# A change to a kernel

A Trainium2 kernel in raw Bass. Each change is traced through the code before it is run; then its result is given, and at the end why.

## The inputs

From the reference program:

~~~python
kernel_name = 'mk_gps_d1_gnn_r8_6ba634'
~~~

The reference program's inputs, by name, type and shape:

~~~text
x: float32 [6250, 256]
src: int32 [200000]
dst: int32 [200000]
L0_gnn_W_l: float32 [256, 256]
L0_gnn_b_l: float32 [256]
L0_gnn_W_r: float32 [256, 256]
L0_gnn_W_ln: float32 [256, 256]
L0_mix_w_qkv: float32 [256, 768]
L0_mix_b_qkv: float32 [768]
L0_mix_kln_g: float32 [32]
L0_mix_kln_b: float32 [32]
L0_mix_vln_g: float32 [32]
L0_mix_vln_b: float32 [32]
L0_mix_w1: float32 [256, 256]
L0_mix_b1: float32 [256]
L0_mix_w2: float32 [256, 256]
L0_mix_b2: float32 [256]
L0_ffn_Wr: float32 [256, 8]
L0_ffn_W1s: float32 [256, 1024]
L0_ffn_b1s: float32 [1024]
L0_ffn_W2s: float32 [1024, 256]
L0_ffn_b2s: float32 [256]
L0_ffn_W1p: float32 [8, 256, 1024]
L0_ffn_b1p: float32 [8, 1024]
L0_ffn_W2p: float32 [8, 1024, 256]
L0_ffn_b2p: float32 [8, 256]
~~~

## The kernel

This version passes the check below. Parts that the changes do not touch are left out, as marked.

~~~python
import concourse.bass as bass
from concourse import mybir
from contextlib import ExitStack
F32 = mybir.dt.float32
I16 = mybir.dt.int16
I32 = mybir.dt.int32
U32 = mybir.dt.uint32
ALU = mybir.AluOpType
ACT = mybir.ActivationFunctionType
AX = mybir.AxisListType.X
RMAX = bass.bass_isa.ReduceOp.max
IND = bass.IndirectOffsetOnAxis
ds = bass.ds
P = 128
NODES, D = 6250, 256
EDGES = 200000
NT = -(-NODES // P)
NP = NT * P
KD = D // P
U = 6
RING = 4
KT = 7
KI = -(-NT // KT)
NKV = NT
SLOT = ((0, 1), (2, 3), (4, 5), (6,))
assert KI * KT == NT
NI = -(-EDGES // (P * U * RING))
# ... lines 28 to 34 stand in the diff
KF = F // P
E, TOPK = 8, 2
AHEAD = 2
PADROWS = NP + P
AREA = NP + P
SLOTS = E * AREA + P
BOTH = 2 * P
LAG = -(-(E * (BOTH - 1) + 1) // (TOPK * P))
PICK = LAG + 1
FIRST = PICK + 1
TILES = NT - 1
HOLD = TILES - 1
GO = HOLD + 3
# ... lines 48 to 65 left out
Q = U // 2
# ... lines 67 to 69 left out
class Plan:
    def __init__(self, eng, **parts):
        self.eng, self.parts = eng, parts
        self.n, self.p, self.q, self.i, self.now, self.touched = (
            eng.alloc_register(n) for n in ("step", "tile", "second", "singles", "now", "touched"))
        self.last_pair, self.open, self.single = (eng.alloc_register(n) for n in ("last_pair", "open", "single"))
        for r, v in ((self.n, 0), (self.p, 0), (self.q, 1), (self.i, 0),
                     (self.last_pair, GO - 1), (self.open, OPEN), (self.single, SINGLE)):
            eng.reg_mov(r, v)
        self.until = {}
        for name, spans in parts.items():
            self.until[name] = eng.alloc_register(f"until_{name}")
            eng.reg_mov(self.until[name], spans[0][1] if spans[0][0] == 0 else 0)
    def look(self, touched):
        self.eng.reg_mov(self.touched, touched)
        self.eng.reg_mov(self.now, BLANK)
        with self.eng.If_lt(self.n, self.touched):
            self.eng.reg_mov(self.now, self.n)
    def rest(self):
        return self.eng.Fori(self.eng.snap(self.n, min_val=0, max_val=TOTAL), TOTAL)
    def left(self):
        self.eng.reg_mov(self.now, self.n)
# ... lines 92 to 98 left out
    def tile(self):
        return self.eng.snap(self.p, min_val=0, max_val=NT - 1)
    def behind(self):
        return self.eng.snap(self.q, min_val=1, max_val=NT)
    def part(self):
        return self.eng.snap(self.i, min_val=0, max_val=STEPS // EACH - 1)
    def start(self, marks):
        for name, spans in self.parts.items():
            for at, end in spans:
                if at in marks:
                    with self.eng.If_eq(self.n, at):
                        self.eng.reg_mov(self.until[name], end)
    def advance(self):
# ... lines 112 to 119 left out
        with eng.If_lt(self.last_pair, self.n):
            self.start((GO, CLOSE))
            with eng.If_eq(self.n, BLANK):
                eng.reg_mov(self.n, OPEN)
# ... lines 124 to 135 left out
class Word:
    def __init__(self, eng, row, most, name="word"):
        self.eng, self.row, self.most = eng, row, most
        self.word = eng.alloc_register(name)
    def look_up(self, it):
        self.eng.reg_mov(self.word, self.eng.value_load(self.row[:, ds(NI - it, 1)], min_val=0, max_val=self.most))
    def now(self):
        return self.eng.snap(self.word, min_val=0, max_val=self.most)
class Own:
    def __init__(self, eng, sem, ready):
        self.eng, self.sem, self.ready = eng, sem, ready
        self.done = eng.alloc_register("own_done")
        eng.reg_mov(self.done, 0)
# ... lines 149 to 160 left out
def gps_layer(nc, x, idx, dst, wl, bl, wr, wln, wkv, bkv, wq, bq, kvg, kvb, w1, b1, w2, b2, wrt,
# ... lines 162 to 164 left out
    with ctx:
        def sb(name, shape, dt=F32):
            return ctx.enter_context(nc.sbuf_tensor(name, shape, dt))
# ... lines 168 to 203 left out
        region = sb("region", [P, NT * D + RING * U * RW])
        x_s = region[:, 0:NT * D].rearrange("p (t d) -> p t d", d=D)
        ring = [region[:, NT * D + b * U * RW:][:, 0:U * RW].rearrange("p (u d) -> p u d", d=RW) for b in range(RING)]
        at = 0
        w1p_s, w2p_s = [], []
        for h in range(2):
            w1p_s.append(region[:, at:at + KD * F].rearrange("p (k f) -> p k f", f=F))
            w2p_s.append(region[:, at + KD * F:at + 2 * KD * F].rearrange("p (j d) -> p j d", d=D))
            at += 2 * KD * F
        hid2_s = region[:, at:at + 2 * F].rearrange("p (j t) -> p j t", t=BOTH)
        at += 2 * F
        b2p_s = region[:, at:at + E * D].rearrange("p (e d) -> p e d", d=D)
        b1p_s = region[:, at + E * D:at + E * (D + KF)].rearrange("p (e j) -> p e j", j=KF)
        assert at + E * (D + KF) <= NT * D
        late = sb("late", [P, NT * RW])
        agg_s = late[:, :].rearrange("p (t d) -> p t d", d=RW)
        dst_s = sb("dst_s", [P, (NG + 2) * U], I16)
        row_s = sb("row_s", [P, (NG + 2) * U], mybir.dt.uint8)
        node_s = sb("node_s", [P, NG + 2])
# ... lines 223 to 229 stand in the diff
        part_s = sb("part_s", [P, RW])
        NS = NG + 2
        span_s = sb("span_s", [1, 2 * NS], I32)
        word_s = sb("word_s", [1, 3, NI + 1], I32)
        hot_flat = onehot[:, :, :].rearrange("p a b -> p (a b)")
        tile_i = hot_flat[:, 0:2 * NS].bitcast(I32)
        xg_s = [late[:, (1 + h) * RW:][:, 0:RW] for h in range(2)]
        yg_s = [late[:, (3 + k) * RW:][:, 0:D] for k in range(EACH)]
        gb2_s = [late[:, (3 + EACH + h) * RW:][:, 0:D] for h in range(2)]
        tick_s = [late[0:1, (5 + EACH) * RW + h * KF:][:, 0:KF] for h in range(4)]
        pad_s = late[:, (6 + EACH) * RW:(7 + EACH) * RW]
        stok_s = [sb(f"stok_s{k}", [P, 1], I32) for k in range(EACH)]
# ... lines 242 to 246 left out
        stok2_s = sb("stok2_s", [P, 2], I32)
        next2_s = sb("next2_s", [P, 2], I32)
        gate2_s = sb("gate2_s", [P, 2])
        pick_s = sb("pick_s", [1, 2], I32)
        pad_i = sb("pad_i", [1, E], I32)
# ... lines 252 to 256 left out
        dst32_s = flat[:, 0:(NG + 2) * U].bitcast(I32)
        node_i = flat[:, (NG + 2) * U:(NG + 2) * U + NS].bitcast(I32)
        rel_s = flat[:, 0:(NG + 2) * U]
# ... lines 260 to 265 left out
        list_rows = down_flat[0:1, 2 * Q * NS:2 * Q * NS + 4 * NI]
# ... lines 267 to 296 left out
        posi_s = sb("posi_s", [P, TOPK], I32)
# ... lines 298 to 301 left out
        tabi_s = late[0:1, tab_at + 4 * LIST:tab_at + 7 * LIST].bitcast(I32).rearrange("p (a b) -> p a b", b=LIST)
        tab_at += 7 * LIST
        own_up, own_down = [w1p_s[0], w1p_s[1]], [w2p_s[0], w2p_s[1]]
        for h in range(2):
            own_up.append(late[:, tab_at:tab_at + KD * F].rearrange("p (k f) -> p k f", f=F))
            own_down.append(late[:, tab_at + KD * F:tab_at + 2 * KD * F].rearrange("p (j d) -> p j d", d=D))
# ... lines 308 to 312 left out
        nti_s = sb("nti_s", [1, 2, E], I32)
# ... lines 314 to 319 left out
        p_h = [pb(f"p_h{i}", [P, 4, P]) for i in range(2)]
        p_y = pb("p_y", [P, 2, D])
        p_kv = [(p_a[:, :, :].rearrange("p a b -> p (a b)"), p_c[:, :, :].rearrange("p a b -> p (a b)"),
                 p_h[0][:, :, :].rearrange("p a b -> p (a b)"), p_h[1][:, :, :].rearrange("p a b -> p (a b)"))[i % 4]
                for i in range(NT)]
        p_win, p_place = p_agg0[0:QW, 0:RW], p_agg1[:, 0:RW]
        p_mix, p_gnn = (p_a[:, i:i + 2, :].rearrange("p a b -> p (a b)") for i in (0, 2))
        HALF = KF // 2
        up_bank = (p_h[0], p_h[1], p_a)
        h_wide = [up_bank[j // 2 % 3][:, j % 2 * 2:j % 2 * 2 + 2, :].rearrange("p a b -> p (a b)") for j in range(KF)]
        h_one = [p_h[j // HALF][:, j % HALF, :] for j in range(KF)]
        y_bank = (p_y[:, 0, :], p_mix)
# ... lines 332 to 338 stand in the diff
            pick taken rows rin rb dt dtc dh dgl dy dyg dw1 dw2
            bp w1p0 w1p1 w2p0 w2p1 pads tok0 tok1 bias0 bias1 xg0 xg1 yt ytc yh ygl yy yg0 yg1 yg2 yg3 scat
            lu0 lu1 lu2 lu3 ld0 ld1 ld2 ld3 lh lgl ly lacc""".split()
        S = {n: sem(f"s_{n}") for n in names}
        s_row = [sem(f"s_row{b}") for b in range(RING)]
        block = ctx.enter_context(nc.Block())
        def rows(ap, t, n=P):
            return ap[ds(t * n, n), :]
        def at_group(it, b):
# ... lines 348 to 353 stand in the diff
                 (wkv_s[:, :, :], wkv), (bkv_s[:, :], bkv)]
        loads_late = [(triu_s[:, :], triu), (eoff_s[:, :], eoff), (wl_s[:, :, :], wl),
                      (wr_s[:, :, :], wr), (wln_s[:, :, :], wln), (bl_s[:, :], bl),
                      (wq_s[:, :, :], wq), (bq_s[:, :], bq), (kvg_s[:, :], kvg),
                      (kvb_s[:, :], kvb), (w1_s[:, :, :], w1), (b1_s[:, :], b1), (w2_s[:, :, :], w2),
                      (b2_s[:, :], b2), (wrt_s[:, :, :], wrt), (b1s_s[:, :], b1s),
                      (b2s_s[:, :], b2s), (hmask_s[:, :, :], hmask)]
        for i, of in enumerate((kvg, kvb)):
            for r in range(P // HC):
                loads_late.append((kcol_s[r * HC:(r + 1) * HC, i:i + 1], of[0:1, 0:HC].rearrange("o d -> d o")))
        WLATE = 16 * len(loads_late)
        WTS = 16 * len(loads)
        @block.sync
        def _(sp):
            for c in range(NT // XCH):
                sp.dma_start(x_s[:, c * XCH:(c + 1) * XCH, :],
                             x[c * XCH * P:(c + 1) * XCH * P, :].rearrange("(t p) d -> p t d", p=P)
# ... lines 371 to 377 stand in the diff
            sp.dma_start(out[NP:NP + P // 2, :], zero_s[0:P // 2, :]).then_inc(S["ost"], 16)
            sp.wait_ge(S["xnst"], 16 * (NT // XCH))
            for to, of in loads_late:
                sp.dma_start(to, of).then_inc(S["wlate"], 16)
            sp.wait_ge(S["span"], 2)
# ... lines 383 to 388 stand in the diff
            e_r, o_r, picks = (sp.alloc_register(n) for n in ("expert", "first_row", "picks"))
            for r in (e_r, o_r, picks):
                sp.reg_mov(r, 0)
            plan = Plan(sp, first=FIRSTS, second=SECONDS, pick=PICKING)
            def look_up_pick():
                sp.reg_add(picks, picks, 1)
                sp.wait_ge(S["const"], 3)
                sp.wait_ge(S["pick"], picks)
                sp.reg_mov(e_r, sp.value_load(pick_s[0:1, 0:1], min_val=0, max_val=E - 1))
                sp.reg_mov(o_r, sp.value_load(pick_s[0:1, 1:2], min_val=0, max_val=SLOTS - BOTH))
                sp.sem_inc(S["taken"], 1)
            def load_pair():
                e = sp.snap(e_r, min_val=0, max_val=E - 1)
                o = sp.snap(o_r, min_val=0, max_val=SLOTS - BOTH)
                d = sp.snap(picks, min_val=1, max_val=PAIRS)
# ... lines 404 to 407 left out
                sp.dma_start(rows2_s[:, :, :], slot_d[ds(o, BOTH), :].rearrange("(h p) w -> p h w", p=P)
                             ).then_inc(S["rows"], 16)
                sp.wait_ge(S["dh"], d * KF)
                sp.dma_start(w1p_s[0], w1p[ds(e, 1), :, :].squeeze(0).rearrange("(k p) f -> p k f", p=P)
                             ).then_inc(S["dw1"], 16)
                sp.wait_ge(S["dy"], d)
                sp.dma_start(w2p_s[0], w2p[ds(e, 1), :, :].squeeze(0).rearrange("(j p) d -> p j d", p=P)
                             ).then_inc(S["dw2"], 16)
            def node(it):
                p, q = plan.tile(), plan.behind()
                with plan.during("first"):
                    sp.wait_ge(S["x2"], p + 1)
                    sp.dma_start(xr_s[:, :], rows(x, at_tile(p))).then_inc(S["xr"], 16)
                    sp.dma_start(xnr_s[:, :], rows(xn_d, at_tile(p))).then_inc(S["xnr"], 16)
# ... lines 422 to 424 left out
                with plan.during("second"):
                    sp.wait_ge(S["o"], q + 1)
                    sp.dma_start(rows(out, q * -1 + NT), o_s[:, :]).then_inc(S["ost"], 16)
                with plan.opening():
                    opening()
            flag, turned = sp.alloc_register("flag"), sp.alloc_register("turned")
            def load_weights(h, s):
                e = sp.value_load(tabi_s[0:1, 0, ds(s, 1)], min_val=0, max_val=E - 1)
                return (lambda: sp.dma_start(w1p_s[1 - h], w1p[ds(e, 1), :, :].squeeze(0).rearrange("(k p) f -> p k f", p=P)
                                             ).then_inc(S[f"w1p{h}"], 16),
                        lambda: sp.dma_start(w2p_s[1 - h], w2p[ds(e, 1), :, :].squeeze(0).rearrange("(j p) d -> p j d", p=P)
                                             ).then_inc(S[f"w2p{h}"], 16))
            def load_rows(h, s):
                o = sp.value_load(tabi_s[0:1, 1, ds(s, 1)], min_val=0, max_val=SLOTS - P)
                sp.dma_start(xg_s[h], slot_d[ds(o, P), :]).then_inc(S[f"xg{h}"], 16)
# ... lines 440 to 445 left out
            def opening():
                sp.wait_ge(S["padi"], 1)
                for e in range(E):
                    o = sp.value_load(pad_i[0:1, e:e + 1], min_val=0, max_val=SLOTS - P)
                    sp.dma_start(slot_d[ds(o, P), :], pad_s).then_inc(S["pads"], 16)
# ... lines 451 to 468 left out
            def single(i, k):
                h = k % 2
                s, n = i * EACH + k, i * (EACH // 2) + k // 2
                o = sp.value_load(tabi_s[0:1, 1, ds(s + AHEAD, 1)], min_val=0, max_val=SLOTS - P)
                same = sp.value_load(tabi_s[0:1, 2, ds(s + AHEAD, 1)], min_val=0, max_val=1)
                sp.reg_mov(turned, sp.snap(s + 1))
# ... lines 475 to 477 left out
                sp.dma_start(xg_s[h], slot_d[ds(o, P), :]).then_inc(S[f"xg{h}"], 16)
                sp.reg_mov(flag, same)
# ... lines 480 to 488 left out
                    sp.wait_ge(S["yy"], s + 1)
                    sp.dma_start(tick_s[2 + h], w1p[0, 0:1, 0:KF]).then_inc(S[f"w2p{h}"], 16)
            def step(it):
                with plan.singles():
                    i = plan.part()
                    for k in range(EACH):
                        single(i, k)
                with sp.Else():
                    node(it)
            sp.wait_ge(S["c1"], 1)
            word = Word(sp, word_s[0:1, 0, :], WIDE * (TOTAL + 1) - 1)
            word.look_up(KI)
# ... lines 501 to 506 stand in the diff
                with plan.left():
                    step(None)
                    plan.advance()
            for h in range(2):
                sp.wait_ge(S[f"w1p{h}"], 16 * (STEPS // 2 + 1))
                sp.wait_ge(S[f"w2p{h}"], 16 * (STEPS // 2 + 1))
                sp.wait_ge(S[f"xg{h}"], 16 * (STEPS // 2 + 1))
            sp.wait_ge(S["yh"], STEPS * KF + HALF)
            sp.wait_ge(S["yy"], STEPS)
            for e in (2, 3):
                for load in own_weights(e):
                    load()
# ... lines 519 to 528 left out
        def _(pool):
            nc.gpsimd.memset(ones_s[:, :], 1.0).then_inc(S["const"], 1)
            nc.gpsimd.memset(eps_s[:, :], EPS)
            nc.gpsimd.memset(zero_s[:, :], 0.0).then_inc(S["const"], 1)
            for b in range(PADG):
                nc.gpsimd.memset(ring[b][:, :, 0:D], 0.0)
            for b in range(RING):
                last = nc.gpsimd.memset(ring[b][:, :, D:RW], 1.0)
            last.then_inc(S["const"], 1)
            pool.wait_ge(S["const"], 3)
            for i in (2, 3):
                pool.dma_start(out[NP + i * P // 4:NP + (i + 1) * P // 4, :], zero_s[0:P // 4, :]
                               ).then_inc(S["scat"], 16)
                pool.dma_start(slot_d[SLOTS - P + i:SLOTS - P + i + 1, 0:D], zero_s[0:1, :]).then_inc(S["sc"], 16)
            pool.wait_ge(S["ext"], 1)
            nc.gpsimd.partition_all_reduce(extr_s[:, :], ext_s[:, :], P, RMAX).then_inc(S["extr"], 1)
# ... lines 545 to 550 stand in the diff
                pool.wait_ge(S["pass_"], group)
                for u in range(U):
                    pool.indirect_dma_start(
                        out=ring[b][:, u, 0:D], out_offset=None, in_=xn_d,
                        in_offset=IND(ap=idx_s[:, b, u:u + 1], axis=0)).then_inc(s_row[b], 16)
                pool.reg_add(group, group, 1)
            for b in range(PADG, RING):
                gather_edges(b)
            with pool.Fori(1, KI) as it:
                for b in range(RING):
                    gather_edges(b)
            spread = pool.alloc_register("spread")
# ... lines 563 to 569 left out
            def add_pair(h):
                pool.wait_ge(S["const"], 3)
                pool.wait_ge(S["dyg"], pairs)
                pool.wait_ge(S["scat"], added)
# ... lines 574 to 576 left out
            def add_single(k):
                pool.wait_ge(S["const"], 3)
                pool.wait_ge(S[f"yg{k}"], units)
                pool.wait_ge(S["scat"], added)
# ... lines 581 to 583 left out
                pool.reg_add(added, added, 16)
            def step(gather):
                for b in range(RING):
# ... lines 587 to 593 left out
                    if b == 2:
                        with plan.during("spread"):
                            scatter_slots()
                        with plan.during("add"):
                            add_pair(1)
                            pool.reg_add(added, added, 32)
# ... lines 600 to 604 left out
            pool.reg_mov(spread, 1)
            pool.wait_ge(S["span"], 2)
            word = Word(pool, word_s[0:1, 0, :], WIDE * (TOTAL + 1) - 1)
            word.look_up(KI)
            pairs, units, added, stored = (pool.alloc_register(n) for n in ("pairs", "units", "added", "stored"))
            pool.reg_mov(pairs, 1)
            pool.reg_mov(units, 2)
            pool.reg_mov(added, 32)
            pool.reg_mov(stored, 16 * (FIRST - 2))
            plan = Plan(pool, first=FIRSTS, second=SECONDS, add=ADDING, spread=SPREADING)
            with pool.Fori(KI, NI) as it:
                plan.look(word.now() >> RING)
# ... lines 617 to 631 left out
        def _(act):
# ... lines 633 to 677 left out
            for n in ("tc", "relu", "g1"):
                act.sem_inc(S[n], 1)
            act.sem_inc(S["gl"], KF)
            act.sem_inc(S["xfp"], 1)
            pairs = act.alloc_register("pairs")
            act.reg_mov(pairs, 0)
            plan = Plan(act, first=FIRSTS, second=SECONDS, pair=PAIRING, pick=PICKING)
            def pair(at, between):
                act.reg_add(pairs, pairs, 1)
                k = act.snap(pairs, min_val=1, max_val=PAIRS)
                act.wait_ge(S["rb"], k)
                for j in range(KF):
                    if j == at:
# ... lines 691 to 695 left out
            def copy_pair():
                act.wait_ge(S["dt"], act.snap(pairs, min_val=0, max_val=PAIRS - 1) + 2)
# ... lines 698 to 779 left out
            def step(it):
                with plan.singles():
                    if it is not None:
                        word.look_up(it + 1)
                    i = plan.part()
# ... lines 785 to 792 left out
            word.look_up(KI)
            with act.Fori(KI, NI) as it:
                plan.look(word.now() >> RING)
# ... lines 796 to 814 left out
        def _(dve):
            V = nc.vector
            own = Own(dve, S["own_dve"], (S["const"], 3))
            for n in ("x2", "o", "pos", "pay", "rin", "taken", "dyg", "yg0", "yg1", "yg2", "yg3"):
                dve.sem_inc(S[n], 1)
            def layer_norm(c):
# ... lines 821 to 827 left out
                V.tensor_scalar(ve_s[:, 0:XCH], mv_s[:, :, 1:2].squeeze(2), EPS, None, ALU.add).then_inc(S["ve"], 1)
                dve.wait_ge(S["sd"], c + 1)
                own.step(V.reciprocal(rs_s[:, 0:XCH], sd_s[:, 0:XCH]))
                V.scalar_tensor_tensor(out=nb_s[:, :], in0=mv_s[:, :, 0:1].squeeze(2), scalar=-1.0, in1=rs_s[:, 0:XCH],
# ... lines 832 to 834 left out
                    i = V.tensor_scalar(xj, xj, mv_s[:, j, 0:1], rs_s[:, j:j + 1], ALU.subtract, ALU.mult)
                i.then_inc(S["xn"], 1)
            by_group = dst_s[:, :].rearrange("p (g u) -> p g u", u=U)
            paired = by_group.rearrange("p g (j r) -> p g j r", r=2)
            def extents():
                dve.wait_ge(S["dstin"], 16)
                def pads_first(to):
                    V.tensor_copy(to[:, 0:2 * U], dst32_s[:, NG * U:])
                    return V.tensor_copy(to[:, 2 * U:], dst32_s[:, 0:NG * U])
                own.step(pads_first(dst_s))
                most, least = (ext_s[:, i * Q * NS:(i + 1) * Q * NS].rearrange("p (g j) -> p g j", j=Q) for i in range(2))
                for to, op in ((most, ALU.max), (least, ALU.min)):
# ... lines 847 to 854 stand in the diff
                    extents()
            dve.wait_ge(S["wts"], WTS)
            dve.wait_ge(S["extr"], 1)
            most, neg = (extr_s[:, i * Q * NS:(i + 1) * Q * NS].rearrange("p (g j) -> p g j", j=Q) for i in range(2))
            V.tensor_reduce(gmax_s, most, AX, ALU.max)
            V.tensor_reduce(gneg_s, neg, AX, ALU.max)
            own.step(V.tensor_tensor(span4_s, most, neg, ALU.add))
            V.tensor_copy(tile_i[:, 0:NS], gmax_s)
            V.tensor_scalar(tile_i[:, NS:], gneg_s, -1.0, None, ALU.mult)
            own.step(V.tensor_reduce(wide_s, span4_s, AX, ALU.max))
            V.tensor_scalar(span_s[0:1, :], tile_i[0:1, :], 7, None, ALU.arith_shift_right).then_inc(S["span"], 1)
            dve.sem_inc(S["added"], 1)
            dve.sem_inc(S["part"], 1)
# ... lines 868 to 872 left out
            touch, other, word, spare_s = (list_rows[:, i * NI:(i + 1) * NI] for i in range(4))
            def group_of(row, b):
                return row[0:1, RING + 1 - b:][:, 0:RING * (NI - 1) + 1:RING]
            wide_f = wide_s[0:1, :]
            dve.wait_ge(S["span"], 1)
            own.step(V.tensor_reduce(touch, span_s[0:1, 2:NS].rearrange("p (i b) -> p i b", b=RING), AX, ALU.max))
            n = 1
            while n < NI:
                V.tensor_tensor(other[:, n:NI], touch[:, n:NI], touch[:, 0:NI - n], ALU.max)
# ... lines 882 to 888 left out
            def pack(row, total, spare, terms):
                terms = [(group_of(source, b + shift), float(first * base ** b))
                         for source, shift, first, base in terms for b in range(RING)]
                for i, (part, factor) in enumerate(terms):
                    to = word_s[:, row, 1:] if i == len(terms) - 1 else spare
                    own.step(V.scalar_tensor_tensor(out=to, in0=part, scalar=factor, in1=total,
# ... lines 895 to 914 left out
            for j in range(Q):
                q = slice(j * WIN, (j + 1) * WIN)
                last = V.tensor_scalar(node_i[q, 0:NS], neg[q, :, j:j + 1].squeeze(2), -1.0, rcol_s[q, :],
# ... lines 918 to 921 left out
            dve.sem_inc(S["rel"], 1)
            xq = dve.alloc_register("extra_dve")
            dve.reg_mov(xq, 1)
            dve.wait_ge(S["span"], 2)
            dve.wait_ge(S["aggz"], 1)
            def hot(g, t):
                return V.scalar_tensor_tensor(out=onehot[:, :, :],
                                              in0=dst_s[:, ds(g * U, U)].unsqueeze(2).to_broadcast([P, U, P]),
                                              scalar=tcol_s[:, ds(t, 1)],
                                              in1=iota_s[:, :].unsqueeze(1).to_broadcast([P, U, P]),
                                              op0=ALU.subtract, op1=ALU.is_equal)
            def window(g, b):
                V.tensor_tensor(winhot[:, b % 2, :, :], row_s[:, ds(g * U, U)].unsqueeze(2).to_broadcast([P, U, WIN]),
                                iota_s[:, 0:WIN].unsqueeze(1).to_broadcast([P, U, WIN]), ALU.is_equal)
                V.tensor_scalar(placehot[0:QW, b % 2, :], iota_s[0:QW, :], node_s[0:QW, ds(g, 1)], None, ALU.is_equal
                                ).then_inc(S["oneh"], 1)
            def add(t):
                a = agg_s[:, ds(t, 1), :]
                return V.tensor_tensor(a, a, p_place.unsqueeze(1), ALU.add)
            wide = dve.alloc_register("wide_dve")
            several = [dve.alloc_register(f"several{i}") for i in range(2)]
            last_r = dve.alloc_register("last_tile")
            word = Word(dve, word_s[0:1, 1, :], SEVERAL * (TOTAL + 1) - 1)
            tiles = Word(dve, word_s[0:1, 2, :], 64 ** RING - 1, "last_tiles")
# ... lines 946 to 948 left out
            def begin(it):
                bits = word.now()
                return it, bits >> (2 * RING), bits, tiles.now(), [dve.snap(last_r, min_val=0, max_val=NT - 1)]
            def extra(g, hi):
                lo = dve.value_load(span_s[0:1, ds(g + NS, 1)], min_val=0, max_val=NT - 1)
                with dve.Fori(lo, dve.snap(hi + 1)) as t:
                    t = dve.snap(t, min_val=0, max_val=NT - 1)
                    hot(g, t).then_inc(S["xoneh"], 1)
                    dve.wait_ge(S["const"], 3)
                    dve.wait_ge(S["xpass"], xq)
                    own.step(add(t))
                    dve.reg_add(xq, xq, 1)
            def state(edges, b):
                it, _, bits, tiles, last = edges
                dve.reg_mov(several[b % 2], (bits >> (RING + b - 1)) & 1)
                last.append(dve.snap((tiles >> (6 * (b - 1))) & 63).with_bounds(min_val=0, max_val=NT - 1))
                if b == RING:
                    dve.reg_mov(last_r, last[b])
            def narrow(edges, b):
                window(at_group(edges[0], b), b)
            def prepare_rest(edges, b):
                g = at_group(edges[0], b)
                dve.reg_mov(wide, (edges[2] >> (b - 1)) & 1)
                with dve.If_eq(wide, 1):
                    extra(g, edges[4][b])
            def keep_part(edges, b):
# ... lines 975 to 982 stand in the diff
                mixed = at_group(it, b)
                def ready():
                    dve.wait_ge(S["const"], 3)
                    dve.wait_ge(S["placed"], g + 1)
                    dve.wait_ge(S["added"], g + 1)
                with dve.If_eq(several[b % 2], 0):
                    ready()
                    add(last[b]).then_inc(S["added"], 1)
                with dve.Else():
                    ready()
                    a = agg_s[:, ds(last[b], 1), :].squeeze(1)
                    V.scalar_tensor_tensor(out=a, in0=p_place, scalar=upper_s[:, ds(mixed, 1)], in1=a,
                                           op0=ALU.mult, op1=ALU.add)
                    own.step(V.tensor_scalar(lower_s[:, 0:1], upper_s[:, ds(mixed, 1)], -1.0, 1.0, ALU.mult, ALU.add))
                    t = dve.snap(last[b] - 1).with_bounds(min_val=0, max_val=NT - 1)
                    a = agg_s[:, ds(t, 1), :].squeeze(1)
                    V.scalar_tensor_tensor(out=a, in0=p_place, scalar=lower_s[:, 0:1], in1=a,
                                           op0=ALU.mult, op1=ALU.add).then_inc(S["added"], 1)
# ... lines 1001 to 1025 left out
            hi = dve.value_load(span_s[0:1, start:start + 1], min_val=0, max_val=NT - 1)
            dve.reg_mov(last_r, hi)
            extra(start, hi)
            dve.reg_mov(several[0], 0)
# ... lines 1030 to 1032 left out
            def kv_iteration(it):
                edges = begin(it)
                state(edges, 1)
                for b in range(RING):
                    keep_part(edges, b)
                    next_rows(it + 1, b)
                    for j in SLOT[b]:
                        m = KT * it + j
                        if m:
                            scale(m - 1)
                        squares(m)
                        if j == SLOT[b][0]:
                            finish(edges, b)
                            if b == RING - 2:
                                look_up(it + 1)
                            if b < RING - 1:
# ... lines 1049 to 1054 stand in the diff
            scale(NT - 1)
            own.step(V.tensor_scalar(base_s[:, :], iota_s[:, 0:E], float(AREA), None, ALU.mult))
            pend, best, onef, cur, rows_f, was = (pickf_s[:, i, :] for i in range(6))
            own.step(V.tensor_copy(cur, base_s[0:1, :]), True)
            pairs, picks, e_next, e_now = (dve.alloc_register(n) for n in ("pairs", "picks", "expert_next", "expert_now"))
            for r, v in ((pairs, 0), (picks, 0), (e_next, 0), (e_now, 0)):
                dve.reg_mov(r, v)
            plan = Plan(dve, first=FIRSTS, second=SECONDS, pair=PAIRING, pick=PICKING)
            def pair_in():
                dve.reg_add(pairs, pairs, 1)
                dve.reg_mov(e_now, e_next)
                k = dve.snap(pairs, min_val=1, max_val=PAIRS)
                dve.wait_ge(S["const"], 3)
                dve.wait_ge(S["rows"], 16 * k)
                dve.wait_ge(S["dyg"], k)
                V.tensor_copy(next2_s[:, :], rows2_s[:, :, D:D + 1].squeeze(2).bitcast(I32))
                own.step(V.tensor_copy(gate2_s[:, :], rows2_s[:, :, D + 1:RW].squeeze(2)))
                dve.sem_inc(S["rin"], 1)
            def next_bias():
                e = dve.snap(e_next, min_val=0, max_val=E - 1)
                dve.wait_ge(S["const"], 3)
                dve.wait_ge(S["bp"], 32)
                V.tensor_copy(b1_h[0][:, :], b1p_s[:, ds(e, 1), :].squeeze(1)).then_inc(S["rb"], 1)
            def pick():
                dve.reg_add(picks, picks, 1)
                k = dve.snap(picks, min_val=1, max_val=PAIRS)
# ... lines 1081 to 1092 left out
                dve.sem_inc(S["pick"], 1)
                dve.reg_mov(e_next, dve.value_load(pick_s[0:1, 0:1], min_val=0, max_val=E - 1))
            def pair_out():
                k = dve.snap(pairs, min_val=1, max_val=PAIRS)
                e = dve.snap(e_now, min_val=0, max_val=E - 1)
# ... lines 1098 to 1101 left out
                for h in range(2):
                    i = V.tensor_tensor(yg2_s[:, h, :], p_y[:, h, :], b2p_s[:, ds(e, 1), :].squeeze(1), ALU.add)
# ... lines 1104 to 1117 left out
            dve.sem_inc(S["kvc"], 1)
# ... lines 1119 to 1141 left out
            at = p_t[:, :, :].rearrange("p (c a) b -> p c (a b)", c=KD)
            dve.wait_ge(S["at"], 1)
            for c, a in enumerate((mean_s, t1_s)):
                o = 1 - c
                last = V.tensor_copy(a[:, o * P:(o + 1) * P], at[:, c, o * P:(o + 1) * P])
                last = V.tensor_tensor(a[:, c * P:(c + 1) * P], at[:, c, c * P:(c + 1) * P], id_s[:, :], ALU.add)
# ... lines 1148 to 1151 left out
            def mean(p, edges):
                t = at_tile(p)
                dve.wait_ge(S["added"], NG + 1 if edges is None else RING * edges[0] + 1)
                own.step(V.tensor_scalar(c_s[:, 0:1], agg_s[:, ds(t, 1), D:D + 1].squeeze(1), 1.0, None, ALU.max))
                own.step(V.reciprocal(c_s[:, 1:2], c_s[:, 0:1]))
                V.tensor_scalar(mean_s[:, :], agg_s[:, ds(t, 1), 0:D].squeeze(1), c_s[:, 1:2], None, ALU.mult
# ... lines 1158 to 1176 left out
            def payload(p):
# ... lines 1178 to 1182 left out
                V.tensor_scalar(xfp_s[:, :, D:D + 1].squeeze(2).bitcast(I32), tcol_s[:, NT:NT + 1].to_broadcast([P, TOPK]),
                                tcol_s[:, ds(p * -1 + NT, 1)], None, ALU.add)
# ... lines 1185 to 1214 left out
            def padding():
                own.step(V.memset(pad_s, 0.0))
                own.step(V.tensor_scalar(pad_s[:, D:D + 1].bitcast(I32), tcol_s[:, NT:NT + 1], float(NP), None, ALU.add))
                V.tensor_copy(pad_i[:, :], base_s[0:1, :]).then_inc(S["padi"], 1)
            def tables():
# ... lines 1220 to 1237 left out
                expert, before, row = (tabf_s[:, i, :] for i in range(3))
# ... lines 1239 to 1241 left out
                own.step(V.scalar_tensor_tensor(out=row, in0=before, scalar=float(P), in1=row, op0=ALU.mult, op1=ALU.add))
                own.step(V.tensor_scalar(row, row, cur[:, 0:1], -float(SLOTS - P), ALU.add, ALU.add))
                own.step(V.tensor_scalar(before, step_no, last[:, E - 1:E], None, ALU.is_lt))
                own.step(V.tensor_tensor(row, row, before, ALU.mult))
                V.tensor_scalar(tabi_s[:, 1, :], row, float(SLOTS - P), None, ALU.add).then_inc(S["tab"], 1)
            def rows_in(h, s, n, free, count):
# ... lines 1248 to 1250 left out
                e = dve.value_load(tabi_s[0:1, 0, ds(s, 1)], min_val=0, max_val=E - 1)
                own.step(V.tensor_copy(gate_s[h][:, :], xg_s[h][:, D + 1:RW]), True)
                own.step(V.tensor_scalar(gb2_s[h], b2p_s[:, ds(e, 1), :].squeeze(1), gate_s[h][:, :], None, ALU.mult),
                         True)
                V.tensor_copy(b1_h[h][:, :], b1p_s[:, ds(e, 1), :].squeeze(1)).then_inc(S[f"bias{h}"], 1)
# ... lines 1256 to 1261 left out
            def single(k):
                i, h = plan.part(), k % 2
# ... lines 1264 to 1267 left out
                V.tensor_copy(stok_s[k][:, :], xg_s[h][:, D:D + 1].bitcast(I32)).then_inc(S[f"tok{h}"], 1)
# ... lines 1269 to 1313 left out
            def iteration(edges):
# ... lines 1315 to 1324 left out
                next_rows(edges[0] + 1, 1)
# ... lines 1326 to 1332 left out
                next_rows(edges[0] + 1, 2)
                unit(2)
                finish(edges, 2)
                look_up(edges[0] + 1)
                state(edges, 4)
                narrow(edges, 4)
                prepare_rest(edges, 3)
                keep_part(edges, 3)
                next_rows(edges[0] + 1, 3)
                unit(3)
                finish(edges, 3)
                narrow(edges, RING + 1)
                prepare_rest(edges, 4)
                finish_node()
# ... lines 1347 to 1358 stand in the diff
            with plan.rest():
                with plan.left():
                    late_step()
                    plan.advance()
            mean(TILES, None)
            gnn_mix(TILES)
            normalise(TILES)
            choose(NT)
            dve.wait_ge(S["ex"], NT + 1)
            own.step(V.tensor_scalar(rv_s[:, 4:5], rv_s[:, 1:2], 1.0, None, ALU.add))
            own.step(V.reciprocal(rv_s[:, 5:6], rv_s[:, 4:5]))
            own.step(V.tensor_tensor(rv_s[:, 4:5], rv_s[:, 5:6], rv_s[:, 1:2], ALU.mult))
# ... lines 1371 to 1389 left out
        def _(pe):
            mm = nc.tensor.matmul
            pe.sem_inc(S["pass_"], RING)
# ... lines 1393 to 1395 left out
            xq = pe.alloc_register("extra_pe")
            pe.reg_mov(xq, 1)
            wide = pe.alloc_register("wide_pe")
            def sums(b):
                for u in range(U):
                    m = mm(p_place, onehot[:, u, :], ring[b][:, u, :], start=u == 0, stop=u == U - 1)
# ... lines 1402 to 1410 left out
            def begin(it):
                bits = word.now()
                return it, bits >> RING, bits
            def aggregate(edges, b):
                it, _, bits = edges
                g = RING * it + b
                pe.reg_mov(wide, (bits >> b) & 1)
                if not isinstance(it, int) or rounds(it, b):
                    pe.wait_ge(s_row[b], 16 * U * rounds(it, b))
                with pe.If_eq(wide, 1):
                    hi = pe.value_load(span_s[0:1, ds(at_group(it, b), 1)], min_val=0, max_val=NT - 1)
                    lo = pe.value_load(span_s[0:1, ds(at_group(it, b) + NS, 1)], min_val=0, max_val=NT - 1)
                    with pe.Fori(lo, pe.snap(hi + 1)):
                        pe.wait_ge(S["const"], 3)
                        pe.wait_ge(S["added"], g + 1)
                        pe.wait_ge(S["xoneh"], xq)
                        sums(b).then_inc(S["xpass"], 1)
                        pe.reg_add(xq, xq, 1)
                pe.wait_ge(S["oneh"], g + 1)
                pe.wait_ge(S["part"], g + 1)
                window_sums(b).then_inc(S["pass_"], 1)
                if b == 0:
                    word.look_up(it + 1)
            def place(edges, b):
                g = RING * edges[0] + b
                pe.wait_ge(S["part"], g + 2)
                pe.wait_ge(S["added"], g + 1)
                mm(p_place, placehot[0:QW, b % 2, :], part_s[0:QW, :], start=True, stop=True).then_inc(S["placed"], 1)
            def transpose(to, of):
                return nc.tensor.transpose(to, of, id_s[:, :])
# ... lines 1441 to 1465 left out
            def kv_iteration(it):
                edges = begin(it)
                for b in range(RING):
# ... lines 1469 to 1482 left out
            for it in range(KI):
# ... lines 1484 to 1497 left out
            m.then_inc(S["at"], 1)
# ... lines 1499 to 1502 left out
            at = (mean_s, t1_s)
            for c in range(KD):
                for k in range(KD):
                    mm(p_h[0][:, 2 * c:2 * c + 2, :].rearrange("p a b -> p (a b)"), at[k][:, c * P:(c + 1) * P], w1_s[:, k, :],
# ... lines 1507 to 1513 left out
            for n in ("mix2", "y", "dt", "dy"):
                pe.sem_inc(S[n], 1)
            pe.sem_inc(S["h"], KF)
            pe.sem_inc(S["dh"], KF)
            pairs = pe.alloc_register("pairs")
            pe.reg_mov(pairs, 0)
            turned = pe.alloc_register("turned")
            pe.reg_mov(turned, 1)
            plan = Plan(pe, first=FIRSTS, second=SECONDS, pair=PAIRING, pick=PICKING)
            pe.wait_ge(S["c1"], 1)
            pe.wait_ge(S["wup"], 32)
# ... lines 1525 to 1580 left out
            def pair_no():
                return pe.snap(pairs, min_val=0, max_val=PAIRS - 1)
            def pair_rows():
                t = pe.snap(turned, min_val=1, max_val=NT)
                pe.wait_ge(S["rows"], 16 * pair_no() + 16)
# ... lines 1586 to 1619 left out
            def node(edges):
# ... lines 1621 to 1668 left out
                with plan.during("second"):
                    pe.wait_ge(S["o"], q)
                    pe.wait_ge(S["dyg"], pe.snap(pairs, min_val=0, max_val=PAIRS) + 1)
# ... lines 1672 to 1729 left out
            def step(edges):
                with plan.singles():
                    i = plan.part()
# ... lines 1733 to 1743 left out
            with pe.Fori(KI, NI) as it:
# ... lines 1745 to 1775 left out
            for m in range(E + 1):
                for j in range(HALF, KF):
                    own_up_product(m, j)
                if m == 0:
                    pe.wait_ge(S["added"], NG + 1)
# ... lines 1781 to 1792 left out
_CONSTS = ["ident", "triu", "valid", "iota", "tcol", "eoff", "hmask", "slot0"]
def kernel(**inputs):
    import numpy as np
    import concourse.bacc as bacc
    from concourse.bass_utils import run_bass_kernel_spmd as run
    v = {k: np.asarray(a) for k, a in inputs.items()}
    def by_rows(w):
        return w.reshape(w.shape[0] // P, P, -1).transpose(1, 0, 2)
    def column(b):
        return b.reshape(-1, P).T
    def wide(b):
        return np.broadcast_to(b.reshape(1, -1), (P, b.size))
    qkv = v["L0_mix_w_qkv"].reshape(D, HEADS, 3, HC)
# ... lines 1806 to 1812 stand in the diff
    slot0 = np.zeros((SLOTS, 2), np.int32)
# ... lines 1814 to 1820 stand in the diff
        "wkv": by_rows(np.concatenate([qkv[:, :, 1].reshape(D, D), qkv[:, :, 2].reshape(D, D)], 1)),
        "bkv": np.concatenate([bqkv[:, 1].reshape(1, D), bqkv[:, 2].reshape(1, D)], 1),
        "wq": by_rows(qkv[:, :, 0].reshape(D, D).T), "bq": column(bqkv[:, 0].reshape(D)),
        "kvg": wide(np.concatenate([v["L0_mix_kln_g"], v["L0_mix_vln_g"]])),
        "kvb": wide(np.concatenate([v["L0_mix_kln_b"], v["L0_mix_vln_b"]])),
        "w1": by_rows(v["L0_mix_w1"]), "b1": column(v["L0_mix_b1"]),
        "w2": by_rows(v["L0_mix_w2"]), "b2": wide(v["L0_mix_b2"]),
        "wrt": by_rows(v["L0_ffn_Wr"]),
        "w1s": by_rows(v["L0_ffn_W1s"]), "b1s": column(v["L0_ffn_b1s"]),
        "w2s": by_rows(v["L0_ffn_W2s"]), "b2s": wide(v["L0_ffn_b2s"]),
        "w1p": v["L0_ffn_W1p"], "b1p": v["L0_ffn_b1p"].reshape(E, KF, P).transpose(0, 2, 1),
        "w2p": v["L0_ffn_W2p"], "b2p": v["L0_ffn_b2p"],
        "ident": np.eye(P, dtype=np.float32),
        "triu": np.triu(np.ones((P, P), np.float32), 1),
        "valid": (np.arange(NKV * P).reshape(NKV, P).T < NODES).astype(np.float32),
        "iota": np.broadcast_to(np.arange(P, dtype=np.float32), (P, P)),
        "tcol": np.concatenate([np.broadcast_to(P * np.arange(NT, dtype=np.float32), (P, NT)),
                                np.arange(P, dtype=np.float32)[:, None]], 1),
        "eoff": np.broadcast_to(NP * np.arange(E, dtype=np.float32), (P, E)),
        "hmask": by_rows(np.kron(np.eye(HEADS, dtype=np.float32), np.ones((HC, HC), np.float32))),
# ... lines 1841 to 1844 left out
    for name in ["x", "idx", "dst"] + _WEIGHTS + _CONSTS:
        arr = np.ascontiguousarray(a[name])
# ... lines 1847 to 1852 left out
~~~

## The check

Each version is built for the chip and then run in the instruction-level simulator with its race detector on. The run must end, and the outputs must be finite and agree with the reference within bounds. A version can fail by a data race, a semaphore race, a deadlock, NaN or inf, wrong values, a read of memory that it has not written, or a refusal by the build. The simulator fills memory that was never written with NaN and refuses most reads of bytes that still belong to an earlier tile.

## Change 1, to the kernel above

~~~diff
--- before.py
+++ after.py
@@ -28,7 +28,7 @@
 NG = NI * RING
 PADG = (NG * U * P - EDGES) // (U * P)
 assert PADG < RING
-TURN = RING * U
+SHELF = 8
 HEADS, HC = 8, 32
 NH2 = 2 * HEADS
 F = 1024
@@ -223,7 +223,7 @@
         upper_s = sb("upper_s", [P, NG + 2])
         lower_s = sb("lower_s", [P, 2])
         idx_s = sb("idx_s", [P, RING, U], I32)
-        list_s = sb("list_s", [P, (NI + 2) * TURN], I16)
+        lists_s = sb("lists_s", [P, SHELF * RING, U], I32)
         onehot = sb("onehot", [P, U, P])
         winhot = sb("winhot", [P, 2, U, WIN])
         placehot = sb("placehot", [P, 2, P])
@@ -332,7 +332,7 @@
         own_bank = (p_y[:, 0, :], p_agg1[:, 0:D])
         WIDE, SEVERAL = 2 ** RING, 4 ** RING
         names = """wts wlate const dstin xin0 xin1 xin2 xin3 xin4 xin5 xin6 xn nrm xna xnst aggz ext extr span own_dve
-            idxin idx oneh pass_ part placed added xoneh xpass rel wup
+            idxin lists idx oneh pass_ part placed added xoneh xpass rel wup
             wk wkc kvt kvtc proj kvn sq ssq ve sd kvp kvs kvc kvcs kvm at atc bqk bqc m1 c1
             xr xnr mean tm tc sage mix1 relu g1 mix2 x2 ve2 sd2 xf xfp txf xfc lg h gl y o ost
             mx ex sel cnt pos pay sc padi tab
@@ -348,6 +348,14 @@
             return it * -RING + (RING * NI + 1 - b)
         def rounds(it, b):
             return it if b < PADG else it + 1
+        def shelf_of(it):
+            return (it * -1 + (NI - 1 + SHELF)) & (SHELF - 1)
+        SPANS = [[1, 1]]
+        for it in range(2, SHELF):
+            if shelf_of(it) + 1 == shelf_of(it - 1):
+                SPANS[-1][1] = it
+            else:
+                SPANS.append([it, it])
         def at_tile(p):
             return p * -1 + (NT - 1)
         loads = [(id_s[:, :], ident), (valid_s[:, :], valid), (iota_s[:, :], iota), (tcol_s[:, :], tcol),
@@ -371,7 +379,28 @@
                              ).then_inc(S[f"xin{c}"], 16)
                 if c == EXT_AT:
                     sp.dma_start(dst32_s, dst).then_inc(S["dstin"], 16)
-            sp.dma_start(list_s[:, :], idx).then_inc(S["idxin"], 16)
+            def first_lists():
+                for b in range(RING):
+                    sp.dma_start(idx_s[:, b, :], idx[RING * NI - 1 - b:RING * NI - b, :, :].squeeze(0)
+                                 ).then_inc(S["idxin"], 16)
+                for near, far in SPANS:
+                    rows, to = NI - 1 - far, shelf_of(far)
+                    n = RING * (far - near + 1)
+                    sp.dma_start(lists_s[:, RING * to:RING * to + n, :], idx[RING * rows:RING * rows + n, :, :].rearrange("g p u -> p g u")
+                                 ).then_inc(S["lists"], 16)
+            row_r, shelf_r = sp.alloc_register("list_rows"), sp.alloc_register("shelf")
+            sp.reg_mov(row_r, NI - 1 - SHELF)
+            def next_lists(it):
+                rev = it * -1 + (NI - 1)
+                sp.reg_mov(shelf_r, sp.snap((rev & (SHELF - 1)) * RING))
+                sp.wait_ge(S["idx"], it * RING + (RING + 1))
+                sp.wait_ge(S["lists"], it * 16 + 16 * len(SPANS))
+                sp.dma_start(lists_s[:, ds(sp.snap(shelf_r, min_val=0, max_val=(SHELF - 1) * RING), RING), :],
+                             idx[ds(sp.snap(row_r, min_val=0, max_val=NI - 1) * RING, RING), :, :].rearrange("g p u -> p g u")
+                             ).then_inc(S["lists"], 16)
+                row = sp.snap(row_r, min_val=0, max_val=NI - 1)
+                sp.reg_mov(row_r, sp.snap(row - ((row + 63) >> 6)))
+            first_lists()
             for to, of in loads:
                 sp.dma_start(to, of).then_inc(S["wts"], 16)
             sp.wait_ge(S["const"], 3)
@@ -383,6 +412,8 @@
             sp.wait_ge(S["rel"], 1)
             sp.dma_start(w1s_s[:, :, :], w1s).then_inc(S["wup"], 16)
             sp.dma_start(w2s_s[:, :, :], w2s).then_inc(S["wup"], 16)
+            with sp.Fori(0, KI) as it:
+                next_lists(it)
             sp.wait_ge(S["kvt"], NT)
             sp.dma_start(b1p_s, b1p.rearrange("e p j -> p e j")).then_inc(S["bp"], 16)
             sp.dma_start(b2p_s, b2p.unsqueeze(0).to_broadcast([P, E, D])).then_inc(S["bp"], 16)
@@ -501,6 +532,7 @@
             with sp.Fori(KI, NI) as it:
                 plan.look(word.now() >> RING)
                 word.look_up(it + 1)
+                next_lists(it)
                 step(it)
                 plan.after()
             with plan.rest():
@@ -545,6 +577,8 @@
             pool.wait_ge(S["xnst"], 16 * (NT // XCH))
             group = pool.alloc_register("group")
             pool.reg_mov(group, 2 + PADG)
+            pool.sem_inc(S["idx"], RING + 1)
+            pool.wait_ge(S["idxin"], 16 * RING)
             def gather_edges(b):
                 pool.wait_ge(S["const"], 3)
                 pool.wait_ge(S["idx"], group)
@@ -847,8 +881,6 @@
                     last = V.tensor_reduce(to, paired, AX, op)
                 own.step(last)
                 V.tensor_scalar(ext_s[:, Q * NS:], ext_s[:, Q * NS:], -1.0, None, ALU.mult).then_inc(S["ext"], 1)
-            dve.wait_ge(S["idxin"], 16)
-            V.tensor_copy(idx_s[:, :, :].rearrange("p b u -> p (b u)"), list_s[:, 0:TURN]).then_inc(S["idx"], RING + 1)
             for c in range(NT // XCH):
                 layer_norm(c)
                 if c == EXT_AT:
@@ -975,8 +1007,12 @@
                 dve.wait_ge(S["const"], 3)
                 dve.wait_ge(S["pass_"], RING * edges[0] + b + RING + 1)
                 V.tensor_copy(part_s[0:QW, :], p_win).then_inc(S["part"], 1)
-            def next_rows(at, b):
-                V.tensor_copy(idx_s[:, b, :], list_s[:, ds(at * TURN + b * U, U)]).then_inc(S["idx"], 1)
+            def next_rows(it, b):
+                if isinstance(it, int):
+                    at = shelf_of(it) * RING
+                else:
+                    at = dve.snap(shelf_of(it) * RING).with_bounds(min_val=0, max_val=(SHELF - 1) * RING)
+                V.tensor_copy(idx_s[:, b, :], lists_s[:, ds(at + (RING - 1 - b), 1), :].squeeze(1)).then_inc(S["idx"], 1)
             def finish(edges, b):
                 it, _, bits, tiles, last = edges
                 g = RING * it + b
@@ -1049,6 +1085,7 @@
                                 state(edges, b + 2)
                             narrow(edges, b + 2)
                     prepare_rest(edges, b + 1)
+            dve.wait_ge(S["lists"], 16 * len(SPANS))
             null_weights()
             for it in range(KI):
                 kv_iteration(it)
@@ -1347,12 +1384,14 @@
                 dve.reg_mov(more, edges[0])
                 with dve.If_lt(more, NI - 1):
                     keep_part(edges, RING)
+                    dve.wait_ge(S["lists"], edges[0] * 16 + 16 * (len(SPANS) + 3 - SHELF))
                     next_rows(edges[0] + 2, 0)
                 pay()
                 plan.after()
             dve.sem_inc(S["ex"], 1)
             more = dve.alloc_register("more")
             keep_part((KI,), 0)
+            dve.wait_ge(S["lists"], 16 * (len(SPANS) + KI + 2 - SHELF))
             next_rows(KI + 1, 0)
             with dve.Fori(KI, NI) as it:
                 iteration(begin(it))
@@ -1806,7 +1845,7 @@
     bqkv = v["L0_mix_b_qkv"].reshape(HEADS, 3, HC)
     x = np.zeros((NP, D), np.float32)
     x[:NODES] = v["x"]
-    src = np.zeros(NG * U * P, np.int16)
+    src = np.zeros((NG + RING) * U * P, np.int32)
     src[:EDGES] = v["src"]
     dst = np.full((NG + 2) * U * P, NP - 1, np.int32)
     dst[:EDGES] = v["dst"]
@@ -1814,7 +1853,7 @@
     slot0[:, 0] = NP + np.arange(SLOTS) % P
     a = {
         "x": x,
-        "idx": np.concatenate([src.reshape(NI, RING, U, P)[::-1, ::-1].reshape(NG * U, P).T, np.zeros((P, 2 * TURN), np.int16)], 1),
+        "idx": src.reshape(NG + RING, U, P).transpose(0, 2, 1),
         "dst": dst.reshape((NG + 2) * U, P).T,
         "wl": by_rows(v["L0_gnn_W_l"].T), "bl": column(v["L0_gnn_b_l"]),
         "wr": by_rows(v["L0_gnn_W_r"].T), "wln": by_rows(v["L0_gnn_W_ln"].T),
~~~

### Trace

**Step 1. The hunks in order.**
- `TURN` goes; `SHELF = 8` comes.
- `list_s` (I16) becomes `lists_s` [P, 32, 6] I32; `idx_s` stays.
- New semaphore `lists`; `idxin` stays.
- `shelf_of` and `SPANS` are added.
- SP: `first_lists` fills `idx_s` and `lists_s` by DMA; `next_lists` refills one shelf.
- SP: `next_lists` is called for trips 0..KI-1 and then in the main loop.
- Pool: `sem_inc(S["idx"], RING + 1)`, then a wait on `idxin` for 64.
- DVE: the wait on `idxin` and the first copy into `idx_s` go.
- DVE: `next_rows` copies from a shelf; three waits on `lists` are added.
- Host: `src` is int32 with RING more groups; `idx` has shape (268, 128, 6).

**Step 2. Constants.** NT = 49, KI = 7, NI = 66 (200000 / 3072 = 65.1), NG = 264. PADG = 2752 // 768 = 3. `shelf_of(it)` is (73 - it) & 7: trip 1 gives 0, trips 2..7 give 7..2. Trip 2 does not continue trip 1 (7 + 1 is not 0), so `SPANS` is [[1,1],[2,7]], length 2. The SBUF total falls: 3264 bytes per partition become 768.

**Step 3. Are the right indices chosen?** `at_group(it, b)` is 265 - b - 4·it, and `pads_first` shifts dst by two groups, so source group 263 - b - 4·it is due. `first_lists` loads `RING * NI - 1 - b` = 263 - b for trip 0: equal. Span [2,7] has rows = 58, to = 2, n = 24: blocks 58..63 go to shelves 2..7. Trip 7 needs block 58 at shelf 2, trip 2 block 63 at shelf 7. Inside a shelf, `RING - 1 - b` picks group 4·(65 - it) + 3 - b. The values agree. Node numbers below 6250 pass exactly through an fp32 copy.

**Step 4. The refill.** `next_lists(0)`: shelf 65 & 7 = 1, row 57, for trip 8, whose `shelf_of` is 1. `next_lists(1)`: shelf 0, row 56, for trip 9; it overwrites trip 1's list and waits for `idx` >= 9, that is 5 plus the four copies `next_rows(1, 0..3)`. A middle trip, 30: shelf 35 & 7 = 3, row 27; trip 38 reads (73 - 38) & 7 = 3. At row 0 the step is (0 + 63) >> 6 = 0, so trips 58..65 reload block 0: in bounds, valid node numbers. Trip 66's copies read that shelf, but the Pool's gather loop ends at trip 65. The write-after-read on the shelves is closed by the wait on `idx`.

**Step 5. Do the DVE's waits name the right refill?** Before the loops: 32, both spans. Before `next_rows(8, 0)`: 16·(2 + 7 + 2 - 8) = 48, refill 0. In trip 7: 7·16 + 16·(-3) = 64, refill 1, for trip 9. In trip 64: 976 = 16·61, refill 58, for trip 66. SP waits until all earlier counts have landed before each refill, so a later refill cannot fill an earlier count. The Trainium skill's DMA page warns of two DMAs in flight on one semaphore; the waits here are for complete totals. These counts hold.

**Step 6. Can SP stall for ever?** In the first loop SP's last wait is `idx` >= 29, met in `kv_iteration(5)`; SP next waits for `kvt` = NT anyway. At main trip 8 it waits for 37, given by `next_rows(8, 3)` in DVE trip 7, after SP's step 7. At trip 65 it waits for 265, given in DVE trip 64. Some node code is left out, but no printed line makes a DVE trip need SP's next step before its third copy. No cycle shows.

**Step 7. Is `idx` ambiguous with two incrementing engines?** Pool adds 5 and DVE adds one per copy. The DVE may come first, but `next_rows(1, 3)` follows `keep_part` with `pass_` >= 8, hence the product of group 3, hence `s_row[3]` and a Pool gather. At most three DVE increments precede the Pool's. SP's wait for 5 cannot be met without the Pool's 5; the wait for 9 needs both. The order of increments varies, yet every threshold means the same set of work.

**Step 8. Who orders the two writers of `idx_s`?** For trip 0, SP's DMAs write `idx_s[:, 0..3, :]` and count in `idxin`. DVE then writes the same bytes in `next_rows(1, b)`. Before, the DVE itself waited for `idxin` and did the first copy, so both writes lay on one engine. Now only the Pool waits: `pool.wait_ge(S["idxin"], 16 * RING)`.

For b = 3 a chain exists: the Pool's wait, gather, `s_row[3]`, PE, `pass_`, `keep_part`. For b = 0 the DVE waits for `pass_` >= 5. The PE's product for group 0 skips its gather wait, because `rounds(0, 0)` is 0 and `if not isinstance(it, int) or rounds(it, b)` is false; b = 1 and 2 are the same, since PADG = 3. Those products read ring buffers which the Pool has memset, and need no gather.

**Step 9. Could another wait carry the order?** The DVE waits for `extr`, but the Pool raises that before its wait on `idxin`. The Pool's `sem_inc` on `idx` also stands before that wait. `wts` and `lists` count other DMAs issued later from the same queue. The Trainium skill's DMA page says completion is not FIFO per issuing engine, and that a DMA's own full count shows that it landed. The page does add that a semaphore write on one SDMA engine follows every earlier write of that engine; with 128 partitions on both DMAs, all 16 engines take part, so on the chip `lists` >= 32 would in effect cover the earlier loads. That is a property of how the DMA was split, not a wait on `idxin`; whether the race detector credits it is not shown. By semaphores alone, the SP loads of `idx_s[:, 0..2, :]` and the DVE copies to them are unordered. If a late load overwrote the copy, trip 1 would gather padding's node 0.

**Step 10. Remaining operands.** The DMA sides have partitions in dim 0 of the SBUF pattern; the "g p u" rearrangement is on the DRAM side. The span of 24 groups makes about 3072 runs over 16 engines, far below 65,535. The gather's own index read for b = 3 follows the wait for 64, so no unwritten byte is read. `TURN` and `list_s` have no other printed use.

**Step 11. Weighing.** Counts, shelves and values agree, and no deadlock shows. The one open place is the write-after-write on `idx_s` for the three padding slots, left without an `idxin` wait on the DVE's path. It is met first, in `kv_iteration(0)`. The forecast is a data race, with the doubt that the later `lists` count on the same queue may be taken as ordering.

Verdict before the run: it fails with a data race (chance of passing: 40 in 100).

### Result

The version passed the check.

## Why change 1 passed

A near version failed with a data race:

~~~text
RaceCondition: Single-core race (core 0)
READ(lists_s) without proper synchronization with prior op WRITE(lists_s) that updates s_lists to 48, but this READ only waited on s_lists >= 32. The prior op is SDMA packets on HWDGE queue of SP (qSPDynamicHW) engines 0,1,2,3,4,5,6,7,8,9,10,11,12,13,14,15 (#49 on engine 0).
Prior Instruction I-156 :  SP DMACopy out=[dt.int32@lists_s_set:R[SP_tmp_150][[192, 128], [6, 4], [1, 6]], R64[SP_bcreg0_lo:SP_bcreg0_hi]] in=[dt.int32@in_idx_set:R[SP_tmp_154][[6, 128], [768, 4], [1, 6]], R64[SP_bcreg0_lo:SP_bcreg0_hi]] queue=qSPDynamicHW mode=Copy oob_is_err=True cce_op=AluOpType.bypass single_packet=False ant_dge_precooked=True  update:S[s_lists]+=16
[cut]
~~~

From that version to this one:

~~~diff
--- before.py
+++ after.py
@@ -352,5 +352,5 @@
             return (it * -1 + (NI - 1 + SHELF)) & (SHELF - 1)
         SPANS = [[1, 1]]
-        for it in range(2, SHELF + 1):
+        for it in range(2, SHELF):
             if shelf_of(it) + 1 == shelf_of(it - 1):
                 SPANS[-1][1] = it
@@ -390,14 +390,15 @@
                                  ).then_inc(S["lists"], 16)
             row_r, shelf_r = sp.alloc_register("list_rows"), sp.alloc_register("shelf")
+            sp.reg_mov(row_r, NI - 1 - SHELF)
             def next_lists(it):
                 rev = it * -1 + (NI - 1)
                 sp.reg_mov(shelf_r, sp.snap((rev & (SHELF - 1)) * RING))
-                ahead = it * -1 + (NI - 1 - SHELF)
-                sp.reg_mov(row_r, sp.snap((ahead - ((ahead + 63) >> 6) * ahead) * RING))
                 sp.wait_ge(S["idx"], it * RING + (RING + 1))
                 sp.wait_ge(S["lists"], it * 16 + 16 * len(SPANS))
                 sp.dma_start(lists_s[:, ds(sp.snap(shelf_r, min_val=0, max_val=(SHELF - 1) * RING), RING), :],
-                             idx[ds(sp.snap(row_r, min_val=0, max_val=RING * (NI - 1)), RING), :, :].rearrange("g p u -> p g u")
+                             idx[ds(sp.snap(row_r, min_val=0, max_val=NI - 1) * RING, RING), :, :].rearrange("g p u -> p g u")
                              ).then_inc(S["lists"], 16)
+                row = sp.snap(row_r, min_val=0, max_val=NI - 1)
+                sp.reg_mov(row_r, sp.snap(row - ((row + 63) >> 6)))
             first_lists()
             for to, of in loads:
@@ -1384,5 +1385,5 @@
                 with dve.If_lt(more, NI - 1):
                     keep_part(edges, RING)
-                    dve.wait_ge(S["lists"], edges[0] * 16 + 16 * (len(SPANS) + 2 - SHELF))
+                    dve.wait_ge(S["lists"], edges[0] * 16 + 16 * (len(SPANS) + 3 - SHELF))
                     next_rows(edges[0] + 2, 0)
                 pay()
@@ -1391,4 +1392,5 @@
             more = dve.alloc_register("more")
             keep_part((KI,), 0)
+            dve.wait_ge(S["lists"], 16 * (len(SPANS) + KI + 2 - SHELF))
             next_rows(KI + 1, 0)
             with dve.Fori(KI, NI) as it:
~~~

The place that could most easily have broken is the handover of a refilled shelf to the DVE. Both spans bring `lists` to 32; `next_lists(0)` brings it to 48 and fills shelf 1, which trip 8 reads. `dve.wait_ge(S["lists"], 16 * (len(SPANS) + KI + 2 - SHELF))` waits for 16·3 = 48 before `next_rows(KI + 1, 0)`. In trip 7, `+ 3 - SHELF` gives 64, refill 1, before `next_rows(9, 0)`.

The near version lacked the first wait, and its `+ 2 - SHELF` gave only 48 in trip 7. Its message names a write by I-156 that brings `s_lists` to 48 and a read that waited for 32. The reading instruction is cut; it is likely `next_rows(8, 0)`. The deciding rule: a read must wait for the count that its writer reaches, unless another wait covers it.

The near version's row arithmetic was also wrong: with `ahead` = 57, (57 + 63) >> 6 = 1, so the row became 0, and with `ahead` = -1 it went negative (not run). The running `row_r` goes 57, 56, ..., 0 and stays there.

The loads of `idx_s` are covered by `dve.wait_ge(S["lists"], 16 * len(SPANS))`, which stands before `kv_iteration(0)`: those loads come earlier on the same SP queue and engines.

On a chip. No chip run of this version is shown, and a pass in the simulator leaves that open.

The trace in hindsight. Step 9 went wrong. It quoted the right fact, that a semaphore write on an SDMA engine lands after every earlier write of that engine, then set it aside as "not a wait on `idxin`" and let step 11 forecast a race. An order needs no wait on that particular semaphore. `first_lists` issues the four `idx_s` loads before the span loads; all have 128 partitions outermost on both sides, so by the Trainium skill's DMA page each uses 16 engines. With `lists` at 32, every engine has posted both later increments, so its earlier `idx_s` writes have landed. The page's warning that completion is not FIFO concerns a later DMA on fewer engines.

That the checker credits this order is likely, from the pass; no message states it.

Step 8's gap in the `idxin` chain is real for b = 0 to 2, but another wait covers it. The counts in steps 4 to 6 recount correctly, and step 5 closed the near version's risk.

To carry over. When a wait on one DMA's semaphore moves to another engine, check whether that engine still waits for the full count of a later DMA from the same queue over the same 16 SDMA engines before calling a race. For refilled shelves, recount the exact total of the refill that each read needs, the first read before the loop included.
